# A change to a kernel

A Trainium2 kernel in Tile. Each change is traced through the code before it is run; then its result is given, and at the end why.

## The inputs

The reference program's inputs, by name, type and shape:

~~~text
L0_attn_x: float32 [8, 512, 512]
L0_attn_w_attn: float32 [512, 1536]
L0_attn_b_attn: float32 [1536]
L0_attn_w_proj: float32 [512, 512]
L0_attn_b_proj: float32 [512]
L0_ffn_w_fc: float32 [2048, 512]
L0_ffn_w_proj: float32 [512, 2048]
~~~

## The kernel

This version passes the check below. Parts that the changes do not touch are left out, as marked.

~~~python
from contextlib import ExitStack
import concourse.bass as bass
import concourse.tile as tile
from concourse import mybir
from concourse.bass import ts
from concourse.masks import make_causal_mask, make_identity
from concourse._compat import with_exitstack
F32 = mybir.dt.float32
F32R = mybir.dt.float32r
F16 = mybir.dt.float16
BF16 = mybir.dt.bfloat16
I32 = mybir.dt.int32
AF = mybir.ActivationFunctionType
# ... lines 14 to 20 stand in the diff
THETA = 10000.0
EPS_LN = 1e-5
# ... lines 23 to 32 stand in the diff
    tc: tile.TileContext,
    x: bass.AP,
    w_attn: bass.AP,
    b_cols: bass.AP,
    w_proj: bass.AP,
    b_proj: bass.AP,
    w_fcT: bass.AP,
    w_outT: bass.AP,
    rope: bass.AP,
    rope_cols: bass.AP,
    out: bass.AP,
):
    nc = tc.nc
    B, T, E = x.shape
    FF = w_fcT.shape[1]
    NT = T // P
    NE = E // P
    NF = FF // P
# ... lines 51 to 58 stand in the diff
    hp_ = ctx.enter_context(tc.tile_pool(name="hp", bufs=1))
    pp = ctx.enter_context(tc.tile_pool(name="pp", bufs=2))
    rowp = ctx.enter_context(tc.tile_pool(name="rowp", bufs=4))
    tp = ctx.enter_context(tc.tile_pool(name="tp", bufs=2))
    small = ctx.enter_context(tc.tile_pool(name="small", bufs=3))
    ps_sc = ctx.enter_context(tc.tile_pool(name="ps_sc", bufs=2, space=PSUM))
    ps_mm = ctx.enter_context(tc.tile_pool(name="ps_mm", bufs=4, space=PSUM))
    def row_tile():
        return rowp.tile([P, 512], F32, tag="row", name="row")
    def mm_tile():
        return ps_mm.tile([P, 512], F32, tag="mm", name="mm")
    def sc_tile():
        return ps_sc.tile([P, 2, 512], F32, tag="sc", name="sc")
    def tiny(n=1, name="tiny"):
        return small.tile([P, n], F32, tag=f"{name}{n}", name=name)
    def f(ap):
        return ap.bitcast(F32)
    ident = const.tile([P, P], F32)
    make_identity(nc, ident)
    ident_r = const.tile([P, P], F32R)
    nc.vector.tensor_copy(ident_r, ident)
    ident_b = const.tile([P, P], BF16)
    make_identity(nc, ident_b)
    mask_b = const.tile([P, P], BF16)
    make_causal_mask(nc, mask_b, mask_val=MASKED)
    ones = const.tile([P, P], F32)
    nc.gpsimd.memset(ones, 1.0)
    mhalf = const.tile([P, 1], F32)
# ... lines 87 to 94 stand in the diff
        mv = tiny(2, "mv")
        for j, r in enumerate(rows):
# ... lines 97 to 110 stand in the diff
    cs = x1p.tile([P, 2, E // 2], F32, tag="x1", name="cs")
    def qk_biases():
        n = 2 * NE
        t = tiny(n, "bt")
        nc.vector.tensor_tensor(bqk, bcol[:, 0:n], rcol[:, 0:n], ALU.mult)
        nc.vector.tensor_tensor(t, bcol[:, n : 2 * n], rcol[:, n : 2 * n], ALU.mult)
        nc.vector.tensor_tensor(bqk, bqk, t, ALU.add)
    def rotate(dst, w, c, s, eng):
        wv = w.rearrange("p s (f two) -> p s f two", two=2)
        dv = dst.rearrange("p s (f two) -> p s f two", two=2)
        a, bb = wv[:, :, :, 0], wv[:, :, :, 1]
        shape = [P, w.shape[1], w.shape[2] // 2]
        c, s = (t[:, None, :].to_broadcast(shape) for t in (c, s))
        for n, (x1, x2, op) in enumerate(((c, s, ALU.subtract), (s, c, ALU.add))):
            t = pp.tile([P, 2, *shape[1:]], F32, tag="p", name="rope")
# ... lines 126 to 145 stand in the diff
        rot = x1p.tile([P, NE, P], F32, tag="x1", name="rot")
# ... lines 147 to 176 stand in the diff
            nc.tensor.matmul(
                vi[:, k : k + 1], ex[0:1, ts(k, P)], ones[0:1, 0:1], start=True, stop=True
            )
        nc.vector.tensor_copy(vinv, vi[:, :NE])
# ... lines 181 to 202 stand in the diff
        nc.sync.dma_start(out=bp_bc, in_=b_proj.partition_broadcast(P))
        add = mm_tile()
        for k in range(NE):
            bv = pp.tile([P, P], F32, tag="p", name="bv")
            nc.vector.tensor_scalar(
                bv, ones, bcol[:, 4 * NE + k : 4 * NE + k + 1], None, ALU.mult
            )
            nc.tensor.matmul(add, bv, raw[:, k, :], start=(k == 0), stop=(k == NE - 1))
# ... lines 211 to 218 stand in the diff
    def pieces(n):
        src = (w_fcT, w_outT)[n].rearrange("(c p) f -> p c f", p=P)
        dst = (wfc, wout)[n]
        for i in range(NF):
            c, f0 = divmod(i * 512, src.shape[2])
            t = tp.tile([P, 512], F32, tag=f"qT8{i % 2}", name="tw")
            nc.sync.dma_start(out=t, in_=src[:, c, f0 : f0 + 512])
            yield i, t, dst[:, c, f0 : f0 + 512]
    tsums = [const.tile([P, NF], F32, tag=f"tsum{n}", name="tsum") for n in range(2)]
    def magnitudes(n):
        for i, t, _ in pieces(n):
            nc.scalar.activation(t, t, AF.Abs, accum_out=tsums[n][:, i : i + 1])
            yield
    def thresholds(n):
        rows = const.tile([P, 1], F32, tag=f"tps{n}", name="tps")
        nc.vector.tensor_reduce(rows, tsums[n], AX.X, ALU.add)
        tot = mm_tile()
        nc.tensor.matmul(tot[:, 0:1], ones, rows, start=True, stop=True)
        inv_n = 1.0 / (E * FF)
        half = const.tile([P, 1], F32, tag=f"thalf{n}", name="thalf")
        nhalf = const.tile([P, 1], F32, tag=f"tnhalf{n}", name="tnhalf")
        gq = const.tile([P, 1], F32, tag=f"tgq{n}", name="tgq")
        nc.vector.tensor_scalar(half, tot[:, 0:1], inv_n, EPS_BIT, ALU.mult, ALU.add)
        nc.vector.tensor_scalar(half, half, 0.5, None, ALU.mult)
        nc.vector.tensor_scalar(nhalf, half, -1.0, None, ALU.mult)
        nc.vector.tensor_scalar(gq, tot[:, 0:1], inv_n, 1.0 / Q_S, ALU.mult, ALU.mult)
        gqs[n], thr[n] = gq, (half, nhalf)
    def ternarize(n):
        for i, t, d in pieces(n):
            half, nhalf = thr[n]
            neg = tp.tile([P, 512], BF16, tag=f"q{i % 2}", name="neg")
            nc.vector.tensor_scalar(neg, t, nhalf, None, ALU.is_lt)
            nc.vector.scalar_tensor_tensor(d, t, half, neg, ALU.is_gt, ALU.subtract)
# ... lines 252 to 291 stand in the diff
                n = 0
                for hw, hx in PASSES:
# ... lines 294 to 301 stand in the diff
                        n += 1
                        if n == 6:
# ... lines 304 to 324 stand in the diff
                        yield
            bias = bqk[:, s * NG + g : s * NG + g + 1]
            hi, lo = (src[:, 1, :], src[:, 0, :]) if s == 0 else (src[:, 2, :], src[:, 3, :])
            nc.scalar.activation(hi, ps, AF.Identity, bias=bias)
            nc.vector.scalar_tensor_tensor(lo, ps, bias, f(hi), ALU.add, ALU.subtract)
            yield
    def stack(u):
        st, src = stacks[u % NST], srcs.pop(u)
        for j in range(2):
            rows = slice((u % 2 * 2 + j) * HD, (u % 2 * 2 + j + 1) * HD)
            for n, sl in enumerate((slice(1, 3), slice(1, 4, 2), slice(0, 3, 2))):
                nc.sync.dma_start(out=f(st[ts(n, HD), j, :, :]), in_=f(src[rows, sl, :]))
        yield
    def maxima(u):
        st, nmx = stacks[u % NST], nmxs[u % 2]
        nm = small.tile([P, NT, 2], F32, tag="nmax", name="nmax")
        for i in range(NT):
            n = (i + 1) * P
            sc = sc_tile()
            for j in range(2):
                nc.tensor.matmul(
                    sc[:, j, : max(n, 256)],
                    st[0:KR, j, 0, ts(i, P)],
                    st[0:KR, j, 1, : max(n, 256)],
                    start=True,
                    stop=False,
                )
# ... lines 352 to 377 stand in the diff
        def key_block(dst, j, c, q0):
            nc.tensor.matmul(
                dst, st[:, j, 1, ts(c, P)], st[:, j, 0, q0 * P :], start=True, stop=False
            )
        for j in range(2):
            ps = sc_tile()
            for c in range(2):
                key_block(ps[:, c, : T - c * P], j, c, c)
                nc.tensor.matmul(ps[:, c, :P], mask_b, ident_b, start=False, stop=True)
            flat = ps.rearrange("p c q -> p (c q)")
            halves.append(exps(flat[:, : 7 * P], [7 * P]))
            yield
        ps = sc_tile()
        for j in range(2):
            key_block(ps[:, j, : 2 * P], j, 3, 2)
            nc.tensor.matmul(ps[:, j, P : 2 * P], mask_b, ident_b, start=False, stop=True)
            key_block(ps[:, j, 2 * P :], j, 2, 2)
            nc.tensor.matmul(ps[:, j, 2 * P : 3 * P], mask_b, ident_b, start=False, stop=True)
        halves.append(exps(ps[:, :, P:], [2, 3 * P]))
        yield
    def weighted(u):
        b, p = divmod(u, NPAIR)
        halves = probs.pop(u)
        if p % 2 == 0:
            ons[b, p // 2] = act1.tile([P, NT, P], F32, tag="on", name="on")
        on = ons[b, p // 2]
        vt = vts[p // 4 * NT : (p // 4 + 1) * NT]
        for j in range(2):
            h = (2 * p + j) % 8
            o = ps_mm.tile([P, NT, 2 * HD + 1], F32, tag="mm", name="o")
            for i in range(NT):
                blocks = []
                for c in range(i + 1):
                    for half in range(2):
                        if c < 2:
                            t = halves[j][half]
                            at = i * P if c == 0 else (3 + i) * P
                        else:
                            t = halves[2][half][:, j, :]
                            at = 0 if c == 3 else (i - 1) * P
                        blocks.append((t[:, at : at + P], vt[c][:, h, :]))
                for n, (pt, v) in enumerate(blocks):
                    nc.tensor.matmul(
                        o[:, i, :], pt, v, start=(n == 0), stop=(n == len(blocks) - 1)
                    )
            rs = tiny(NT, "rs")
            nc.vector.reciprocal(rs, o[:, :, 2 * HD])
            os_ = small.tile([P, NT, HD], F32, tag="os", name="os", bufs=2)
            nc.vector.tensor_reduce(
                os_,
                o[:, :, : 2 * HD].rearrange("p i (a d) -> p i d a", a=2),
                AX.X,
                ALU.add,
            )
# ... lines 432 to 438 stand in the diff
            )
# ... lines 440 to 450 stand in the diff
        nc.gpsimd.tensor_scalar(nm, mv[:, 0:1], -1.0, None, ALU.mult)
        if scale is None:
            inv_sqrt(r, mv[:, 1:2], EPS_LN)
        else:
            nc.gpsimd.tensor_scalar(r, mv[:, 1:2], scale, scale, ALU.mult, ALU.mult)
            inv_sqrt(r, r, EPS_LN)
            nc.gpsimd.tensor_scalar(r, r, scale, None, ALU.mult)
        return nm, r
# ... lines 459 to 470 stand in the diff
                n += 1
# ... lines 472 to 478 stand in the diff
        nc.sync.dma_start(out=x1, in_=x[b, ts(i, P), :])
        nc.gpsimd.tensor_tensor(x1, x1, y, ALU.add)
        x1s[b, i] = x1
        yield
    def scale_of(top):
        s = tiny(name="qs")
        nc.vector.reciprocal(s, top)
        nc.vector.tensor_scalar(s, s, Q_S, None, ALU.mult)
        return s
    def quantised_T(rows, s, q=None, qT=None):
        n = rows.shape[1] // P
        if q is None:
            q = [tp.tile([P, n * P], F16, tag=f"q{h}", name="q") for h in range(2)]
        if qT is None:
            qT = [
                tp.tile([P, n, P], F16, tag=f"qT{n}{h}", name="qT", bufs=1 if n == NE else 2)
                for h in range(2)
            ]
        nc.vector.tensor_scalar(rows, rows, s, Q_S, ALU.mult, ALU.min)
        nc.scalar.copy(q[0], rows)
        nc.vector.scalar_tensor_tensor(q[1], rows, -Q_S, q[0], ALU.max, ALU.subtract)
        for h in range(2):
            nc.sync.dma_start_transpose(out=qT[h], in_=q[h])
        return qT
    ff = {}
    def ff_front(b, c, spare=False):
        x1 = x1s[b, c]
        mv = stats(x1)
        nm = tiny(name="nm")
        nc.vector.tensor_scalar(nm, mv[:, 0:1], -1.0, None, ALU.mult)
        xs = row_tile()
        nc.gpsimd.tensor_scalar(xs, x1, nm, 1.0, ALU.add, ALU.mult)
        top = tiny(name="top")
        nc.vector.tensor_reduce(top, xs, AX.X, ALU.max, apply_absolute_value=True)
        r1, v2, sc = tiny(name="r1"), tiny(name="v2"), tiny(name="fsc")
        inv_sqrt(r1, mv[:, 1:2], EPS_LN)
        nc.gpsimd.tensor_scalar(v2, mv[:, 1:2], r1, r1, ALU.mult, ALU.mult)
        inv_sqrt(v2, v2, EPS_BIT)
        nc.gpsimd.tensor_scalar(sc, top, r1, v2, ALU.mult, ALU.mult)
        nc.gpsimd.tensor_scalar(sc, sc, gqs[0], None, ALU.mult)
        qT = None
        if spare:
            t = act1.tile([P, 2, NE, P], F16, tag="on", name="qT")
            qT = [t[:, half] for half in range(2)]
        ff[b, c] = [quantised_T(xs, scale_of(top), qT=qT), sc]
        yield
    def ff_expand(b, c, spare=False):
# ... lines 526 to 536 stand in the diff
        pss = []
        for o2 in range(2):
            ps = sc_tile()
            pss.append(ps)
            for o1 in range(2):
                o = 2 * o2 + o1
                for n in range(2 * NE):
                    nc.tensor.matmul(
                        ps[:, o1, :],
                        xsT[n // NE][:, n % NE, :],
                        wfc[:, n % NE, ts(o, 512)],
                        start=(n == 0),
                        stop=(n == 2 * NE - 1),
                    )
            nc.scalar.activation(
                h[:, ts(o2, 1024)],
                ps.rearrange("p a f -> p (a f)"),
                AF.Gelu,
                scale=sc,
                accum_out=hsum[:, o2 : o2 + 1],
            )
            yield
        nm = tiny(name="hnm")
        nc.vector.tensor_scalar(nm, hsum[:, 0:1], hsum[:, 1:2], -1.0 / FF, ALU.add, ALU.mult)
        hsq, htop = tiny(2, "hsq"), tiny(2, "htop")
        for o2 in range(2):
            hh = h[:, ts(o2, 1024)]
            nc.gpsimd.tensor_scalar(hh, hh, nm, 1.0, ALU.add, ALU.mult)
            nc.vector.tensor_reduce(
                htop[:, o2 : o2 + 1], hh, AX.X, ALU.max, apply_absolute_value=True
            )
        for o2 in range(2):
            junk = tp.tile([P, 1024], BF16, tag="q0", name="junk")
            nc.scalar.activation(
                junk, h[:, ts(o2, 1024)], AF.Square, accum_out=hsq[:, o2 : o2 + 1]
            )
        top = tiny(name="htop")
        nc.vector.tensor_reduce(top, htop, AX.X, ALU.max)
        s = scale_of(top)
        r, sc = tiny(name="hr"), tiny(name="hsc")
        nc.gpsimd.tensor_scalar(r, hsq[:, 0:1], hsq[:, 1:2], 1.0 / FF, ALU.add, ALU.mult)
        inv_sqrt(r, r, EPS_BIT)
        nc.gpsimd.tensor_scalar(sc, top, r, gqs[1], ALU.mult, ALU.mult)
        yield
        hTs = []
        for o2 in range(2):
            hTs.append(quantised_T(h[:, ts(o2, 1024)], s, q[o2], qT[o2]))
            yield
        ff[b, c] = [hTs, sc]
    def ff_contract(b, c):
        hTs, sc = ff.pop((b, c))
        ps = mm_tile()
        n = 0
        for o2, hT in enumerate(hTs):
            for half in range(2):
                for k in range(NF // 2):
                    nc.tensor.matmul(
                        ps,
                        hT[half][:, k, :],
                        wout[:, o2 * NF // 2 + k, :],
                        start=(n == 0),
                        stop=(n == 2 * NF - 1),
                    )
                    n += 1
                    if n % 4 == 0:
                        yield
        nm, r = norm_coeffs(stats(ps), sc)
        y = row_tile()
        nc.vector.tensor_scalar(y, ps, nm, r, ALU.add, ALU.mult)
        nc.gpsimd.tensor_tensor(y, y, x1s.pop((b, c)), ALU.add)
        nc.sync.dma_start(out=out[b, ts(c, P), :], in_=y)
        yield
    def step(gen):
        return next(gen, None)
    def run(*gens):
        for gen in gens:
            for _ in gen:
                pass
    def weave(main, fill):
        n = 0
        for k, m in enumerate(main):
            step(m)
            while n * len(main) < (k + 1) * len(fill):
                step(fill[n])
                n += 1
    xTs, srcs, probs, ons, oTs, x1s = {}, {}, {}, {}, {}, {}
    NU = B * NPAIR
    idle = iter(())
    def body():
        nc.sync.dma_start(
            out=cs.rearrange("p a f -> p (a f)"),
            in_=rope.rearrange("a f -> (a f)").partition_broadcast(P),
        )
        X1 = prepare_x(0)
        run_some(X1, 2)
        make_qk_weights(0, 0)
        make_qk_weights(1, 0)
        nc.sync.dma_start(out=bcol, in_=b_cols)
        nc.sync.dma_start(out=rcol, in_=rope_cols)
        qk_biases()
        run(X1)
        fill_constants()
        make_qk_weights(0, 1)
        QK = queries_keys(0, 0)
        run_some(QK, 4)
        make_qk_weights(1, 1)
        run(QK, stack(0), stack(1), queries_keys(0, 1))
        M, S = idle, maxima(0)
        run_some(S, NT)
        make_v_weights()
        run(values(0, 0))
        T = [ternarize(0), ternarize(1)]
        for u in range(NU):
            b, p = divmod(u, NPAIR)
            M, S = S, maxima(u + 1) if u + 1 < NU else idle
            A = probabilities(u)
            W = weighted(u - 1) if u else idle
            G = gather(*divmod((u - 3) // 2, NG)) if p % 2 and u > 2 else idle
            if u + 2 < NU:
                run(stack(u + 2))
            fill = []
            if p in (1, 3):
                fill += [queries_keys(b, (p + 3) // 2)] * 8
            if p == 4:
                fill += [values(b, 1)] * 8
            if b + 1 < B:
                if p in (5, 7):
                    fill += [queries_keys(b + 1, (p - 5) // 2)] * 8
                if p == 3:
                    X1 = prepare_x(b + 1)
                if p == 4:
                    fill += [X1] * 4
                if p == 6:
                    fill += [values(b + 1, 0)] * 8
            P0 = idle
            if b:
                if p == 1:
                    P0 = project(b - 1, 0)
                if p == 2:
                    for i in range(1, NT):
                        fill += [project(b - 1, i)] * 2
            fb, n = divmod(u - NPAIR - 2, NPAIR)
            X = ff_expand(fb, n // 2) if fb >= 0 and n % 2 == 0 else idle
            C = ff_contract(fb, n // 2) if fb >= 0 and n % 2 else idle
            run_some(M, 1)
            if p:
                run_some(X, 2)
            if fb >= 0 and n % 2 and n < NPAIR - 1:
                run(ff_front(fb, n // 2 + 1))
            if p == 0:
                weave([X, S, X, S, S, A, W, S, A, W, A], fill)
            else:
                weave([S, S, G, S, S, P0, P0, A, W, A, W, A], fill)
            run(P0)
            if p == 1 and b:
                run(ff_front(b - 1, 0))
            if p == 3 and b + 1 < B:
                run_some(X1, 2)
            weave([C] * 8, [])
            run(X, C)
            run(*fill)
            if u < 2:
                run(magnitudes(u))
            if u in (0, 2):
                make_qk_weights(0, u // 2 + 2)
                make_qk_weights(1, u // 2 + 2)
            if u == 3:
                make_proj_weights()
                thresholds(0)
                thresholds(1)
            if 4 <= u < 8:
                run_some(T[(u - 4) // 2], 8)
        tail()
    def run_some(gen, n):
        for _ in range(n):
            step(gen)
    def tail():
        b = B - 1
        X = ff_expand(b - 1, 3)
        W = weighted(NU - 1)
        run(ff_front(b - 1, 3)) if (b - 1, 3) not in ff else None
        weave([X, W, X, W], [])
        run(X)
        run(gather(b, NG - 1), project(b, 0), ff_front(b, 0), project(b, 1), ff_front(b, 1, True))
        run(ff_contract(b - 1, 3), project(b, 2), project(b, 3))
        Xs = [ff_expand(b, c, c % 2 == 1) for c in range(NT)]
# ... lines 723 to 735 left out
):
# ... lines 737 to 739 left out
    freqs = np.float32(THETA) ** -(np.arange(0, HD, 2, dtype=np.float32) / np.float32(HD))
# ... lines 741 to 744 left out
    rope_cols = np.concatenate(
        [np.tile(t.reshape(-1, P).T, (1, 2)) for t in per_column], axis=1
    )
    cols = np.asarray(L0_attn_b_attn).reshape(-1, P).T
    n_qk = cols.shape[1] // 3 * 2
    swapped = cols[:, :n_qk].reshape(P // 2, 2, n_qk)[:, ::-1].reshape(P, n_qk)
    b_cols = np.concatenate([cols[:, :n_qk], swapped, cols[:, n_qk:]], axis=1)
    given = {
# ... lines 753 to 757 left out
        "w_fcT": np.asarray(L0_ffn_w_fc).T,
        "w_outT": np.asarray(L0_ffn_w_proj).T,
# ... lines 760 to 764 left out
    for name, a in given.items():
        a = np.ascontiguousarray(a)
        arrays[f"in_{name}"] = a
        args.append(
            nc.dram_tensor(
                f"in_{name}", a.shape, mybir.dt.from_np(a.dtype), kind="ExternalInput"
            ).ap()
        )
    args.append(nc.dram_tensor("out", given["x"].shape, F32, kind="ExternalOutput").ap())
# ... lines 774 to 777 left out
~~~

## The check

Each version is built for the chip and then run in the instruction-level simulator with its race detector on. The run must end, and the outputs must be finite and agree with the reference within bounds. A version can fail by a data race, a semaphore race, a deadlock, NaN or inf, wrong values, a read of memory that it has not written, or a refusal by the build. The simulator fills memory that was never written with NaN and refuses most reads of bytes that still belong to an earlier tile. Tile gives a tile its slot at its first write; tiles of one tag take their slots in the order in which the code first writes them, while other ready work may be reordered; a deadlock over slots is found when the kernel is built.

## Change 1, to the kernel above

~~~diff
--- before.py
+++ after.py
@@ -14,7 +14,6 @@
 ALU = mybir.AluOpType
 AX = mybir.AxisListType
 PSUM = bass.MemoryType.PSUM
-DRAM = bass.MemoryType.DRAM
 P = 128
 N_HEAD = 16
 HD = 32
@@ -23,10 +22,12 @@
 EPS_BIT = 1e-6
 Q_B = 128.0
 Q_S = 32768.0
-MASKED = -float(2.0**100)
+MASKED = -float(2.0**126)
+X_S = 2.0**10
+V_S = 2.0**5
 EXP_SHIFT = 5.5
 KR = 3 * HD
-KM = KR + 8
+KM = KR + 16
 @with_exitstack
 def block_kernel(
     ctx: ExitStack,
@@ -51,8 +52,6 @@
     NG = N_HEAD // 4
     NPAIR = N_HEAD // 2
     const = ctx.enter_context(tc.tile_pool(name="const", bufs=1))
-    dram = ctx.enter_context(tc.tile_pool(name="dram", bufs=1, space=DRAM))
-    wp_ = ctx.enter_context(tc.tile_pool(name="wp_", bufs=3))
     x1p = ctx.enter_context(tc.tile_pool(name="x1p", bufs=4))
     act1 = ctx.enter_context(tc.tile_pool(name="act1", bufs=1))
     srcp = ctx.enter_context(tc.tile_pool(name="srcp", bufs=1))
@@ -87,8 +86,8 @@
     nc.gpsimd.memset(mhalf, -0.5)
     shift = const.tile([P, 1], F32)
     nc.gpsimd.memset(shift, EXP_SHIFT)
-    def inv_sqrt(dst, var, eps):
-        nc.gpsimd.tensor_scalar(dst, var, eps, None, ALU.add)
+    def inv_sqrt(dst, var, eps, times=1.0):
+        nc.gpsimd.tensor_scalar(dst, var, eps, times**-2, ALU.add, ALU.mult)
         nc.gpsimd.tensor_tensor(dst, dst, mhalf, ALU.pow)
     def stats(*rows):
         st = small.tile([P, 4, 6], F32, tag="st", name="st")
@@ -97,14 +96,14 @@
             nc.vector.bn_stats(st[:, j, :], r)
         nc.vector.bn_aggr(mv, st[:, : len(rows), :])
         return mv
-    def split(dst_hi, dst_lo, src):
-        nc.scalar.copy(dst_hi, src)
-        nc.vector.tensor_tensor(dst_lo, src, f(dst_hi), ALU.subtract)
-    def transpose4(rows):
-        tr = mm_tile()
-        for k in range(NE):
-            nc.tensor.transpose(tr[:, ts(k, P)], rows[:, ts(k, P)], ident)
-        return tr
+    def top_of(dst, ps, rows):
+        m = tiny(name="wm")
+        nc.vector.tensor_reduce(m, rows, AX.X, ALU.max, apply_absolute_value=True)
+        nc.tensor.matmul(ps, ones, m, start=True, stop=True)
+        nc.vector.tensor_scalar(dst, ps, 2.0**-34, None, ALU.max)
+        nc.vector.tensor_scalar(
+            dst.bitcast(I32), dst.bitcast(I32), 0x7F800000, None, ALU.bitwise_and
+        )
     bcol = const.tile([P, 5 * NE], F32)
     rcol = const.tile([P, 4 * NE], F32)
     bqk = const.tile([P, 2 * NG], F32)
@@ -126,20 +125,14 @@
             eng.tensor_tensor(t[:, 0], a, x1, ALU.mult)
             eng.tensor_tensor(t[:, 1], bb, x2, ALU.mult)
             eng.tensor_tensor(dv[:, :, :, n], t[:, 0], t[:, 1], op)
-    w_dram, w_made = {}, {}
-    def w_tile():
-        return wp_.tile([P, 1024], F32R, tag="w", name="wt")
-    def keep(key, wt):
-        w_dram[key] = dram.tile([P, 1024], F32, tag=f"wd{key}", name="wd")
-        nc.sync.dma_start(out=w_dram[key], in_=f(wt))
-        w_made[key] = wt
-    def weights(key):
-        if key in w_made:
-            return w_made.pop(key)
-        wt = w_tile()
-        nc.sync.dma_start(out=f(wt), in_=w_dram[key])
-        return wt
     wr = w_attn.rearrange("(c p) f -> p c f", p=P)
+    wqk = {
+        (s, g): const.tile([P, 2, E], F16, tag=f"w{'qk'[s]}{g}", name="wqk")
+        for s in range(2)
+        for g in range(NG)
+    }
+    qk_top = const.tile([P, 2 * NG], F32)
+    e_scale = const.tile([P, NG], F32)
     def make_qk_weights(s, g):
         w = x1p.tile([P, NE, P], F32, tag="x1", name="wraw")
         nc.sync.dma_start(out=w, in_=wr[:, :, s * E + g * P : s * E + (g + 1) * P])
@@ -147,30 +140,41 @@
         at = slice(g * P // 2, (g + 1) * P // 2)
         rotate(rot, w, cs[:, 0, at], cs[:, 1, at], nc.gpsimd if s and g > 1 else nc.vector)
         rot = rot.rearrange("p c f -> p (c f)")
-        wt = w_tile()
-        nc.scalar.copy(wt[:, 0:512], rot)
-        nc.vector.tensor_tensor(wt[:, 512:1024], rot, f(wt[:, 0:512]), ALU.subtract)
-        keep(f"{'qk'[s]}{g}", wt)
-    def qk_weights(s, g):
-        return weights(f"{'qk'[s]}{g}").rearrange("p (h k f) -> p h k f", h=2, k=NE)
+        n = s * NG + g
+        top, sc = tiny(name="wtop"), tiny(name="wsc")
+        top_of(top, mm_tile()[:, 0:1], rot)
+        nc.vector.reciprocal(sc, top)
+        nc.vector.tensor_scalar(sc, sc, 2.0**14, None, ALU.mult)
+        nc.vector.tensor_scalar(qk_top[:, n : n + 1], top, 2.0**-14 / X_S, None, ALU.mult)
+        nc.vector.tensor_scalar(
+            bqk[:, n : n + 1], bqk[:, n : n + 1], sc, X_S, ALU.mult, ALU.mult
+        )
+        if s:
+            nc.vector.tensor_tensor(
+                e_scale[:, g : g + 1], qk_top[:, g : g + 1], qk_top[:, n : n + 1], ALU.mult
+            )
+        hi, lo = (wqk[s, g][:, h, :] for h in range(2))
+        nc.scalar.activation(hi, rot, AF.Copy, scale=sc)
+        nc.vector.scalar_tensor_tensor(lo, rot, sc, hi, ALU.mult, ALU.subtract)
     vinv = const.tile([P, NE], F32)
+    wv = [const.tile([P, NE, E], F16, tag=f"wv{h}", name="wv") for h in range(2)]
     def make_v_weights():
         raw = hp_.tile([P, NE, E], F32, tag="h", name="wvraw")
         nc.sync.dma_start(out=raw, in_=wr[:, :, 2 * E : 3 * E])
         tot = mm_tile()
         for k in range(NE):
-            wabs = pp.tile([P, E], F32, tag="p", name="wabs")
-            nc.scalar.activation(wabs, raw[:, k, :], AF.Abs)
-            nc.tensor.matmul(tot, ones, wabs, start=(k == 0), stop=(k == NE - 1))
-        bnd = x1p.tile([P, E], F32, tag="x1", name="bnd")
+            sq = pp.tile([P, E], F32, tag="p", name="sq")
+            nc.scalar.activation(sq, raw[:, k, :], AF.Square)
+            nc.tensor.matmul(tot, ones, sq, start=(k == 0), stop=(k == NE - 1))
+        vs = x1p.tile([P, E], F32, tag="x1", name="vs")
         ex = x1p.tile([P, E], F32, tag="x1", name="ex")
-        nc.vector.tensor_scalar(bnd, tot, float(E) ** 0.5 * 1.001, 2.0**-90, ALU.mult, ALU.max)
+        nc.vector.tensor_scalar(vs, tot, float(E) * 1.01, 2.0**-100, ALU.mult, ALU.max)
+        nc.gpsimd.tensor_tensor(vs, vs, mhalf.to_broadcast([P, E]), ALU.pow)
         nc.vector.tensor_scalar(
-            ex.bitcast(I32), bnd.bitcast(I32), 0x7F800000, None, ALU.bitwise_and
+            vs.bitcast(I32), vs.bitcast(I32), 0x7F800000, None, ALU.bitwise_and
         )
-        vs = bnd
-        nc.vector.reciprocal(vs, ex)
-        nc.vector.tensor_scalar(vs, vs, 2.0**14, None, ALU.mult)
+        nc.vector.reciprocal(ex, vs)
+        nc.vector.tensor_scalar(vs, vs, 2.0**14 * V_S, None, ALU.mult)
         nc.vector.tensor_scalar(ex, ex, 2.0**-14, None, ALU.mult)
         vi = mm_tile()
         for k in range(NE):
@@ -181,22 +185,12 @@
         for half in range(2):
             at = slice(half * 256, (half + 1) * 256)
             w = raw[:, :, at]
-            nc.vector.tensor_tensor(
-                w, w, vs[:, None, at].to_broadcast([P, NE, 256]), ALU.mult
-            )
-            wts = [w_tile() for _ in range(2)]
-            hi, lo = (wt.rearrange("p (k f) -> p k f", k=NE) for wt in wts)
-            nc.scalar.copy(hi, w)
-            nc.vector.tensor_tensor(lo, w, f(hi), ALU.subtract)
-            for h in range(2):
-                keep(f"v{half}{h}", wts[h])
-                if half:
-                    w_made.pop(f"v{half}{h}")
-    def v_weights(half):
-        return [weights(f"v{half}{h}").rearrange("p (k f) -> p k f", k=NE) for h in range(2)]
+            nc.vector.tensor_tensor(w, w, vs[:, None, at].to_broadcast([P, NE, 256]), ALU.mult)
+            nc.scalar.copy(wv[0][:, :, at], w)
+            nc.vector.tensor_tensor(wv[1][:, :, at], w, wv[0][:, :, at], ALU.subtract)
     bp_bc = const.tile([P, E], F32)
-    wph = const.tile([P, NE, E], F32R)
-    wpl = const.tile([P, NE, E], F32R)
+    wp = [const.tile([P, NE, E], F16, tag=f"wp{h}", name="wp") for h in range(2)]
+    p_scale = const.tile([P, 1], F32)
     def make_proj_weights():
         raw = hp_.tile([P, NE, E], F32, tag="h", name="wpraw")
         nc.sync.dma_start(out=raw, in_=w_proj.rearrange("(c p) f -> p c f", p=P))
@@ -211,8 +205,13 @@
         nc.vector.scalar_tensor_tensor(bp_bc, add, float(E) ** -0.5, bp_bc, ALU.mult, ALU.add)
         for k in range(NE):
             nc.vector.tensor_scalar(raw[:, k, :], raw[:, k, :], vinv[:, k : k + 1], None, ALU.mult)
-        nc.scalar.copy(wph, raw)
-        nc.vector.tensor_tensor(wpl, raw, f(wph), ALU.subtract)
+        top, sc = tiny(name="wtop"), tiny(name="wsc")
+        top_of(top, mm_tile()[:, 0:1], raw.rearrange("p k f -> p (k f)"))
+        nc.vector.reciprocal(sc, top)
+        nc.vector.tensor_scalar(sc, sc, 2.0**14, None, ALU.mult)
+        nc.vector.tensor_scalar(p_scale, top, float(E) ** -0.5 * 2.0**-14, None, ALU.mult)
+        nc.scalar.activation(wp[0], raw, AF.Copy, scale=sc)
+        nc.vector.scalar_tensor_tensor(wp[1], raw, sc, wp[0], ALU.mult, ALU.subtract)
     wfc = const.tile([P, NE, FF], BF16)
     wout = const.tile([P, NF, E], BF16)
     gqs, thr = {}, {}
@@ -252,40 +251,49 @@
             yield
     NST = 3
     stacks = [const.tile([KM, 2, 2, T], F32R, tag=f"st{n}", name="st") for n in range(NST)]
-    nmxs = [const.tile([P, KR + 64], F32R, tag=f"nmx{n}", name="nmx") for n in range(2)]
+    nmxs = [const.tile([P, KR + 4 * 17], F32R, tag=f"nmx{n}", name="nmx") for n in range(2)]
     vts = [
         const.tile([P, N_HEAD // 2, 2 * HD + 1], F16, tag=f"vt{n}", name="vt") for n in range(2 * NT)
     ]
     def fill_constants():
-        for st in stacks:
-            for j in range(2):
-                nc.gpsimd.memset(f(st[KR:KM, j, 1, :]), 1.0)
+        for j in range(2):
+            own = tiny(name="own")
+            cols = ident[:, KR:KM].rearrange("p (h j i) -> p h j i", h=2, j=2)[:, :, j, :]
+            nc.vector.tensor_reduce(own, cols, AX.XY, ALU.add)
+            for st in stacks:
+                nc.gpsimd.tensor_scalar(
+                    st[KR:KM, j, 1, :],
+                    ones[KR:KM, 0:1].to_broadcast([KM - KR, T]),
+                    own[KR:KM, :],
+                    None,
+                    ALU.mult,
+                )
         for t in nmxs:
             nc.gpsimd.memset(f(t), 0.0)
         for t in vts:
             nc.gpsimd.memset(t[:, :, 2 * HD : 2 * HD + 1], 1.0)
     def prepare_x(b):
-        xT = xTs[b] = [act1.tile([P, NE, T], F32R, tag=f"xT{h}", name="xT") for h in range(2)]
-        xns = []
-        for c in range(NT + 2):
-            if c >= 2:
-                tr = transpose4(xns[c - 2]).rearrange("p (k t) -> p k t", t=P)
-                at = ts(c - 2, P)
-                split(xT[0][:, :, at], xT[1][:, :, at], tr)
-            if c < NT:
-                xn = row_tile()
-                nc.sync.dma_start(out=xn, in_=x[b, ts(c, P), :])
-                mv = stats(xn)
-                r, nm = tiny(name="r"), tiny(name="nm")
-                inv_sqrt(r, mv[:, 1:2], EPS_LN)
-                nc.gpsimd.tensor_scalar(nm, mv[:, 0:1], -1.0, None, ALU.mult)
-                nc.gpsimd.tensor_scalar(xn, xn, nm, r, ALU.add, ALU.mult)
-                xns.append(xn)
-            yield
+        xT = xTs[b] = [act1.tile([P, NT, NE, P], F16, tag=f"xT{h}", name="xT") for h in range(2)]
+        for c in range(NT):
+            xn = row_tile()
+            nc.sync.dma_start(out=xn, in_=x[b, ts(c, P), :])
+            mv = stats(xn)
+            r, nm = tiny(name="r"), tiny(name="nm")
+            inv_sqrt(r, mv[:, 1:2], EPS_LN, X_S)
+            nc.gpsimd.tensor_scalar(nm, mv[:, 0:1], -1.0, None, ALU.mult)
+            nc.gpsimd.tensor_scalar(xn, xn, nm, r, ALU.add, ALU.mult)
+            yield
+            halves_T(xn, [t[:, c] for t in xT])
+            yield
+    def halves_T(rows, dst):
+        q = [tp.tile([P, rows.shape[1]], F16, tag=f"hT{h}", name="hT") for h in range(2)]
+        nc.scalar.copy(q[0], rows)
+        nc.gpsimd.tensor_tensor(q[1], rows, q[0], ALU.subtract)
+        for h in range(2):
+            nc.sync.dma_start_transpose(out=dst[h], in_=q[h])
     PASSES = ((0, 0), (1, 0), (0, 1))
     def values(b, half):
             xT = xTs[b]
-            w = v_weights(half)
             for c in range(NT):
                 vt = vts[half * NT + c]
                 ps = mm_tile()
@@ -294,8 +302,8 @@
                     for k in range(NE):
                         nc.tensor.matmul(
                             ps[:, :256],
-                            xT[hx][:, k, ts(c, P)],
-                            w[hw][:, k, :],
+                            xT[hx][:, c, k, :],
+                            wv[hw][:, k, half * 256 : (half + 1) * 256],
                             start=(n == 0),
                             stop=(n == 3 * NE - 1),
                         )
@@ -304,21 +312,28 @@
                             yield
                 v = ps[:, :256].rearrange("p (h d) -> p h d", d=HD)
                 hi = vt[:, :, 0:HD]
-                nc.scalar.copy(hi, v)
-                nc.vector.tensor_tensor(vt[:, :, HD : 2 * HD], v, hi, ALU.subtract)
+                back = 1.0 / (X_S * V_S)
+                nc.scalar.activation(hi, v, AF.Copy, scale=back)
+                nc.vector.scalar_tensor_tensor(
+                    vt[:, :, HD : 2 * HD], v, back, hi, ALU.mult, ALU.subtract
+                )
                 yield
     def queries_keys(b, g):
         xT = xTs[b]
         src = srcp.tile([P, 4, T], F32R, tag="src", name="src")
         srcs[b * NPAIR + 2 * g] = srcs[b * NPAIR + 2 * g + 1] = src
         for s in range(2):
-            w = qk_weights(s, g)
+            w = wqk[s, g].rearrange("p h (k f) -> p h k f", f=P)
             ps = mm_tile()
             n = 0
             for hw, hx in PASSES:
                 for k in range(NE):
                     nc.tensor.matmul(
-                        ps, w[:, hw, k, :], xT[hx][:, k, :], start=(n == 0), stop=(n == 3 * NE - 1)
+                        ps,
+                        w[:, hw, k, :],
+                        xT[hx][:, :, k, :],
+                        start=(n == 0),
+                        stop=(n == 3 * NE - 1),
                     )
                     n += 1
                     if n % 3 == 0 and n < 3 * NE:
@@ -352,26 +367,26 @@
                 nc.tensor.matmul(sc[:, j, ts(i, P)], ident_b, mask_b, start=False, stop=True)
             nc.vector.tensor_reduce(nm[:, i, :], sc[:, :, :n], AX.X, ALU.max, negate=True)
             yield
-        d = nmx[:, KR:].rearrange("p (j s) -> p j s", s=32)
-        hi, lo = d[:, :, 0:28:9], d[:, :, 4:32:9]
-        nmT = nm.rearrange("p i j -> p j i")
-        nc.vector.tensor_copy(hi, nmT)
-        nc.vector.tensor_tensor(lo, nmT, f(hi), ALU.subtract)
-        for j in range(2):
-            tr = ps_mm.tile([P, T], F32R, tag="mm", name="mT")
-            for i in range(NT):
-                at = (j * NT + i) * 8
-                nc.tensor.transpose(tr[:KM, ts(i, P)], nmx[:, at : at + KM], ident_r)
-            nc.scalar.copy(st[KR:KM, j, 0, :], f(tr[KR:KM, :]))
+        d = nmx[:, KR:].rearrange("p (i s) -> p i s", s=17)
+        hi, lo = d[:, :, 0:8:4], d[:, :, 8:16:4]
+        nc.vector.tensor_copy(hi, nm)
+        nc.vector.tensor_tensor(lo, nm, f(hi), ALU.subtract)
+        tr = ps_mm.tile([P, T], F32R, tag="mm", name="mT")
+        for i in range(NT):
+            nc.tensor.transpose(tr[:KM, ts(i, P)], nmx[:, i * 16 : i * 16 + KM], ident_r)
+        rows = f(tr[KR:KM, None, :]).to_broadcast([KM - KR, 2, T])
+        nc.scalar.copy(st[KR:KM, :, 0, :], rows)
         yield
     def probabilities(u):
         st = stacks[u % NST]
         halves = probs[u] = []
+        g = u % NPAIR // 2
+        scale = e_scale[:, g : g + 1]
         def exps(ps, shape):
             p = pp.tile([P, *shape], F32, tag="p", name="p")
             hi = pp.tile([P, *shape], F16, tag="ph", name="ph", bufs=4)
             lo = pp.tile([P, *shape], F16, tag="pl", name="pl", bufs=4)
-            nc.scalar.activation(p, ps, AF.Exp, bias=shift)
+            nc.scalar.activation(p, ps, AF.Exp, bias=shift, scale=scale)
             nc.scalar.copy(hi, p)
             (nc.gpsimd if len(shape) == 1 else nc.vector).tensor_tensor(lo, p, hi, ALU.subtract)
             return hi, lo
@@ -432,7 +447,7 @@
             nc.vector.scalar_tensor_tensor(
                 on[:, :, ts(h % 4, HD)],
                 os_,
-                float(E) ** -0.5,
+                1.0,
                 rs[:, :, None].to_broadcast([P, NT, HD]),
                 ALU.mult,
                 ALU.mult,
@@ -440,11 +455,8 @@
             yield
     def gather(b, g):
         on = ons.pop((b, g))
-        tr = mm_tile()
-        for i in range(NT):
-            nc.tensor.transpose(tr[:, ts(i, P)], on[:, i, :], ident)
-        oT = oTs[b, g] = [act1.tile([P, T], F32R, tag=f"oT{g}{h}", name="oT") for h in range(2)]
-        split(oT[0], oT[1], tr)
+        oT = oTs[b, g] = [act1.tile([P, NT, P], F16, tag=f"oT{g}{h}", name="oT") for h in range(2)]
+        halves_T(on.rearrange("p i f -> p (i f)"), oT)
         yield
     def norm_coeffs(mv, scale=None):
         nm, r = tiny(name="nm"), tiny(name="r")
@@ -459,12 +471,12 @@
     def project(b, i):
         ps = mm_tile()
         n = 0
-        for w, half in ((wph, 0), (wpl, 0), (wph, 1)):
+        for hw, ho in PASSES:
             for k in range(NE):
                 nc.tensor.matmul(
                     ps,
-                    oTs[b, k][half][:, ts(i, P)],
-                    w[:, k, :],
+                    oTs[b, k][ho][:, i, :],
+                    wp[hw][:, k, :],
                     start=(n == 0),
                     stop=(n == 3 * NE - 1),
                 )
@@ -472,7 +484,7 @@
                 if n == 6:
                     yield
         y = row_tile()
-        nc.vector.tensor_tensor(y, ps, bp_bc, ALU.add)
+        nc.vector.scalar_tensor_tensor(y, ps, p_scale, bp_bc, ALU.mult, ALU.add)
         nm, r = norm_coeffs(stats(y))
         nc.gpsimd.tensor_scalar(y, y, nm, r, ALU.add, ALU.mult)
         x1 = x1p.tile([P, E], F32, tag="x1", name="x1")
@@ -526,11 +538,13 @@
         xsT, sc = ff.pop((b, c))
         q = qT = [None, None]
         if spare:
-            h = act1.tile([P, FF], F32, tag="xT0", name="h")
+            h = hp_.tile([P, FF], F32, tag="h", name="h")
             t = srcp.tile([P, 2, 2, FF // 2], F16, tag="src", name="q")
             q = [[t[:, o2, half] for half in range(2)] for o2 in range(2)]
-            t = act1.tile([P, 2, 2, NF // 2, P], F16, tag="xT1", name="qT")
-            qT = [[t[:, o2, half] for half in range(2)] for o2 in range(2)]
+            qT = []
+            for o2 in range(2):
+                t = act1.tile([P, 2, NF // 2, P], F16, tag=f"xT{o2}", name="qT")
+                qT.append([t[:, half] for half in range(2)])
         else:
             h = hp_.tile([P, FF], F32, tag="h", name="h")
         hsum = tiny(2, "hsum")
~~~

### Trace

1. Hunks in order.
- Constants: `DRAM` removed; `MASKED` becomes -2^126; `X_S`, `V_S` added; `KM` = 96+16 = 112.
- Pools: `dram` and `wp_` (3 x 4 KiB) go.
- `inv_sqrt` gains `times`; `split` and `transpose4` give way to `top_of`.
- `make_qk_weights`: DRAM keep/reload replaced by eight F16 `wqk` tiles, plus `qk_top`, `e_scale`; it now scales `bqk[:, n:n+1]` in place.
- `make_v_weights`, `make_proj_weights`: F16 `wv`, `wp`, and `p_scale`.
- `nmxs` width 164; `fill_constants` writes a selector into `st[KR:KM, j, 1, :]`.
- `prepare_x`: `xT` is F16 `[P, NT, NE, P]`, made by `halves_T` (tags `hT0`, `hT1`); now 8 yields.
- `values`, `queries_keys`, `maxima`, `probabilities`, `weighted`, `gather`, `project`: new layouts and scales.
- `ff_expand`: spare `h` moves to tag "h"; `qT` to tags `xT0`, `xT1`.
- `body()` and `qk_biases()` are not touched.

2. Constants and `inv_sqrt`. (var+eps) * X_S^-2 to the power -0.5 gives X_S/std. A normalised row of 512 stays below about 22.6, and 22.6*1024 = 23,170, which F16 holds. -2^126 is a power of two and bf16 holds it. The default `times=1.0` leaves the other callers with a factor of one.

3. `make_qk_weights`, the new operands. `top` and `sc` are written before use; `qk_top` column n is written before `e_scale` reads it, provided s=0 runs before s=1 for one g. `body()` does that: `make_qk_weights(0, 0)` then `(1, 0)`, and so on. `rot` is read by `top_of` after `rotate`. The remaining operand is `bqk[:, n : n + 1]`, read and written by one `nc.vector.tensor_scalar`. Who writes it before? The only other writer is `qk_biases`: `nc.vector.tensor_tensor(bqk, bcol[:, 0:n], rcol[:, 0:n], ALU.mult)`, covering all 8 columns.

4. Running `body()` from the top: `prepare_x(0)`, `run_some(X1, 2)`, `make_qk_weights(0, 0)` (n = 0), `make_qk_weights(1, 0)` (n = NG = 4), and only then `nc.sync.dma_start(out=bcol, in_=b_cols)`, the `rcol` load, and `qk_biases()`. So at n = 0 and n = 4 the instruction reads `bqk` columns 0 and 4, which nothing has written. Could reordering put `qk_biases` first? The dependency runs in code order: the biases' full-width write comes after the in-place access of the same bytes, so it must stay behind it. Thus the read meets unwritten SBUF, filled with NaN, on every schedule.

5. What follows if that read were tolerated: NaN * sc * X_S is NaN in columns 0 and 4, then `qk_biases` overwrites all columns with finite, unscaled biases. Columns 0 and 4 would never get their sc * X_S factor, so heads of g = 0 would carry a bias too small by that factor. For g = 1, 2, 3 the scaling comes after `qk_biases` and is right. So a secondary wrong-value fault exists wherever those biases are not zero.

6. V weights. |w| <= sqrt(sum of squares), so w*vs is at most about 2^19/sqrt(512) = 23,170; F16 holds it. `vs` is written from PSUM by VectorE, then GpSimd works on SBUF only, so GpSimd's lack of PSUM access is respected. `back` = 1/(X_S*V_S) undoes the two factors, and `ex` = 2^-14/power matches `vinv`.

7. Projection. `sc` = 2^14/top, with `p_scale` = top * E^-0.5 * 2^-14; the factor dropped in `weighted` (now 1.0) returns here. `p_scale` is a [P, 1] SBUF pointer, written at u = 3 in `make_proj_weights`; the first `project` needs b >= 1, hence u >= 8.

8. `nmxs` windows. For i the transpose takes columns 16i to 16i+111; the last is 48+112 = 160 <= 164. Block i sits at 96+17i+4j+8h, so it lands in rows 96+i+4j+8h. Neighbours: i=1 with block 0 gives at most -16+12 < 0; i=0 with block 1 gives 17 > 15. The `own` pattern "(h j i)" selects the same rows. The copy reads PSUM on ScalarE into `st[KR:KM, :, 0, :]`, start partition 96. Scores therefore get the right negated maxima.

9. `prepare_x` timing. At p = 3, `run_some(X1, 2)` now reaches `halves_T` for c = 0, so batch b+1's `xT` is first written in code before `values(b, 1)` at p = 4 reads batch b's. Does the single slot lock up? The new write waits for the release of the old tile, whose last readers are those matmuls; they need `wv`, `vts` and PSUM tag "mm", none of which waits on the new `xT`. The `hT` ring of 2 holds c = 0 and c = 1 meanwhile, and the `gather` of p = 3 stands before X1 in code. No cycle appears in the printed lines, because other ready work may pass.

10. Spare `h` on tag "h" has one slot in `hp_`, where two slots served before. Whether the `Xs` generators are interleaved so as to form a cycle is decided in lines 723 to 735, which are left out. An `h` write only waits for the previous `h` readers, and those do not need the new `h`. Spare `qT` is 2*8*128*2 = 4 KiB, equal to one `xT` tile.

11. Space per partition: `wqk` +16 KiB, `wv` +8, `hT` +4; `wp_` -12, `wp` -8, `xT` -8, `oT` -8. The net falls, so no shortage arises from it.

12. Ranking. The read of `bqk` columns 0 and 4 before any write is certain on every schedule and comes near the start. The missing bias scale would only show at the output, and the slot questions of steps 9 and 10 are merely possible. The NaN fill makes a NaN report the nearest alternative name for the same fault. The forecast is a failure as a read of memory never written, at the in-place `bqk` scaling in `make_qk_weights(0, 0)`.

Verdict before the run: it reads memory that it has not written, or goes out of bounds (chance of passing: 4 in 100).

### Result

The version read memory that it had not written, or went out of bounds.

~~~text
RuntimeError: Attempt to read data for sbuf tensor bqk_113 (id: 15) accessed memory that's uninitialized
~~~

## Trying a fix

Steps 3 and 4 found this fault. The message's tensor bqk_113 is the const tile `bqk`; at n = 0 and n = 4, `make_qk_weights` scales its columns in place before `qk_biases` writes them. A repair must put both bias loads and `qk_biases` first, which also restores the missing factor of step 5.

~~~diff
--- before.py
+++ after.py
@@ -644,9 +644,9 @@
         X1 = prepare_x(0)
         run_some(X1, 2)
-        make_qk_weights(0, 0)
-        make_qk_weights(1, 0)
         nc.sync.dma_start(out=bcol, in_=b_cols)
         nc.sync.dma_start(out=rcol, in_=rope_cols)
         qk_biases()
+        make_qk_weights(0, 0)
+        make_qk_weights(1, 0)
         run(X1)
         fill_constants()
~~~

`qk_biases` needs only `bcol` and `rcol`, so it can run first and fill all eight columns; each column is then scaled once, before `queries_keys` reads it. No tile or byte is added. What remains are faults the first one hid, such as values out of bounds. No cycle shows in the printed lines, so a pass is more likely than not. Chance of passing: 74 in 100.

The patched version passed the check.

The pass confirms that loading `bcol` and `rcol` and running `qk_biases()` first cures the fault: columns 0 and 4 are filled and then scaled. The rest of the change stands. The pass also clears the doubts about the early `xT` write and the single slot of tag "h", as both lines stayed. The move sets the two loads and `qk_biases` earlier in code, so that the scaling of columns 0 and 4 now follows their first write; it was not run on a chip.

## Why change 1 failed

The rule, from the code and the message: an in-place update needs an earlier write of the same bytes. The same call order stood in the kernel before the change and was safe there, because `make_qk_weights` did not touch `bqk`.

A chip would be harmed too (not run): it would scale stale bytes, and `qk_biases()` would then overwrite them, leaving wrong scores wherever the g = 0 biases are not zero.

The trace in hindsight. Step 4 decided it by running `body()` from the top, after step 3 had picked out the operand and its only other writer. Both hold.

The second fault, in step 5, follows from the same order and went with it. Step 9's doubt about a lock-up is settled: those `prepare_x` lines stand in the patched version, which passed. Step 10 rested on left-out lines; the pass settles it too, since `hp_` still has one slot and the build found no deadlock.

To carry over. When a change makes a helper update a shared tile in place, follow the call sequence from its start and check that the bytes of each update are written before it. A fill of those bytes that comes after it would also erase the update.
